# A change to a kernel

A Trainium2 kernel in raw Bass. Each change is traced through the code before it is run; then its result is given, and at the end why.

## The kernel

This version passes the check below. Parts that the changes do not touch are left out, as marked.

~~~python
from contextlib import ExitStack
import concourse.bass as bass
from concourse import mybir
F32 = mybir.dt.float32
BF16 = mybir.dt.bfloat16
I32 = mybir.dt.int32
ALU = mybir.AluOpType
ACT = mybir.ActivationFunctionType
AX = mybir.AxisListType
N = 3125
E = 100000
B = 112
NB = 28
NP = B * NB
LASTB = N - (NB - 1) * B
C = 782
LASTC = E - 127 * C
T = 896
NQ = T // 4
ROWS = 128 * T
RW = 19
D = 160
# ... lines 23 to 28 stand in the diff
        self.own, self.last = own, (own, 0)
    def wait_ge(self, sem, value):
        if value > self.seen.get(sem.name, 0):
            self.eng.wait_ge(sem, value)
            self.seen[sem.name] = value
    def wait_own(self):
        self.wait_ge(*self.last)
    def done(self, inst, sem=None):
        sem = sem or self.own
        inst.then_inc(sem, 1)
        self.count[sem.name] = self.count.get(sem.name, 0) + 1
        self.last = (sem, self.count[sem.name])
        return self.last
def gnn_program(nc, a, out):
    with ExitStack() as ctx:
        def sb(name, shape, dt=F32):
            return ctx.enter_context(nc.sbuf_tensor(name, shape, dt))
        def sem(name):
            return ctx.enter_context(nc.semaphore(name))
# ... lines 48 to 53 stand in the diff
        W = sb("W", [128, T])
        BT = sb("BT", [1, NQ], I32)
        ident = sb("ident", [128, 128])
        identb = sb("identb", [128, 128], BF16)
        iota = sb("iota", [128, B])
        iotab = sb("iotab", [128, B], BF16)
        ones = sb("ones", [128, 128])
        rmask = sb("rmask", [B, 1])
# ... lines 62 to 67 stand in the diff
        def carve(n, parts=128):
            r = AR[0:parts, cur[0]:cur[0] + n]
            cur[0] += n
            assert cur[0] <= 48840, cur[0]
            return r
        X = carve(NB * 128, B).rearrange("p (b f) -> p b f", f=128)
# ... lines 74 to 80 left out
        sort_end = cur[0]
        HT1 = carve(3 * B).rearrange("p (g n) -> p g n", g=3)
        HT2 = carve(3 * B, 33).rearrange("p (g n) -> p g n", g=3)
# ... lines 84 to 104 left out
        ring0 = cur[0]
# ... lines 106 to 123 left out
        SSQ = carve(4 * 8).rearrange("p (g n) -> p g n", g=4)
# ... lines 125 to 130 left out
        one_row = ones[0:1, 0:B]
        k = [0]
# ... lines 133 to 171 stand in the diff
        SQ = tab_flat[0:B, 0:NB * D].rearrange("p (b f) -> p b f", f=D)
        SQ128 = SQ[:, :, 0:128]
# ... lines 174 to 199 left out
        def row(v1):
# ... lines 201 to 209 left out
        s_pool = sem("s_pool")
        s_ld = [sem(f"s_ld{i}") for i in range(4)]
        s_sc = [sem(f"s_sc{i}") for i in range(8)]
        s_w = [sem(f"s_w{i}") for i in range(14)]
        s_tab = sem("s_tab")
        s_rg = [sem(f"s_rg{i}") for i in range(4)]
        s_st = [sem(f"s_st{i}") for i in range(4)]
        s_nb = [sem(f"s_nb{i}") for i in range(4)]
        s_nl = [sem(f"s_nl{i}") for i in range(4)]
        s_g = [sem(f"s_g{i}") for i in range(32)]
        s_ste = [sem(f"s_ste{i}") for i in range(4)]
        s_r2 = sem("s_r2")
        s_o = sem("s_o")
        s_vown, s_sown, s_pown = sem("s_vown"), sem("s_sown"), sem("s_pown")
        s_dve, s_act, s_pe = sem("s_dve"), sem("s_act"), sem("s_pe")
        s_tp, s_ts, s_mm, s_aev, s_dev = (sem(n) for n in ("s_tp", "s_ts", "s_mm", "s_aev", "s_dev"))
# ... lines 226 to 238 stand in the diff
                    "ga0 init0 pad0 gedge0 ga1 sum0 var0 hc0_0 hc0_1 hc0_2 hc0_3 "
# ... lines 240 to 248 stand in the diff
            i = PH.index(p)
            return NB * sum(SETS[:i]) + b * SETS[i] + s + 1 if b >= 0 else 0
        def mm_at(p, b):
            return NB * PH.index(p) + b + 1 if b >= 0 else 0
# ... lines 253 to 263 left out
        def tile_at(layer, t):
            return layer * T + t + 1 if t >= 0 else 0
        def gath_at(layer, t):
# ... lines 267 to 272 stand in the diff
            if cache.get("g") != g8 and cache.get("h") != g8:
                cache["h"], cache["vh"] = cache.get("g"), cache.get("v")
                _, vs = nc.values_load_multi_w_load_instructions(
                    BT[0:1, g8 * 4:g8 * 4 + 4], engines=[ENG[name]], min_val=0, max_val=NB,
                    skip_runtime_bounds_check_because="a sum of NB comparisons, so 0 to NB")
                cache["g"], cache["v"] = g8, vs
            return (cache["v"] if cache["g"] == g8 else cache["vh"])[j % 4]
# ... lines 280 to 323 stand in the diff
                    w.wait_ge(s_dve, DV["tw0"])
                else:
                    w.wait_ge(s_tab, 32 + 32 * (layer - 1))
                for t in range(T):
                    g = layer * T + t
                    if layer < 2:
                        if t >= 32:
                            w.wait_ge(s_sum, quad_at(layer, t // 4 - 8))
                        e.indirect_dma_start(
                            out=XJ1[:, t % 32, :], out_offset=None, in_=tabs_d[0][:, :],
                            in_offset=bass.IndirectOffsetOnAxis(ap=SRC[:, t:t + 1], axis=0)).then_inc(s_g[g % 32], 16)
                    else:
                        if t >= 32:
                            w.wait_ge(s_px, quad_at(layer - 2, t // 4 - 8))
                        e.indirect_dma_start(
                            out=XJ2[:, t % 32, :], out_offset=None, in_=tabs_d[1][:, :],
                            in_offset=bass.IndirectOffsetOnAxis(ap=SRC[:, t:t + 1], axis=0)).then_inc(s_g[g % 32], 16)
        def sync_program(e):
# ... lines 342 to 361 stand in the diff
            load(0, WE, a["w_encT"])
            load(0, BE, row(a["b_enc"]))
            load(0, WT[0:1, :], row(a["w_timeT"]))
            load(0, WT[1:2, :], row(a["b_time"]))
# ... lines 366 to 369 left out
            for l in range(2):
                w.wait_ge(s_dve, DV["henc"] if l == 0 else DV["edge0"])
# ... lines 372 to 381 left out
                w.wait_ge(s_dve, DV["henc"] if l == 0 else DV["h0_3"])
# ... lines 383 to 390 left out
                load(i, WU1v[:, 0, D:161], a["wg"][l, 0:128].unsqueeze(1))
                load(i, WU2v[0:32, 0, D:161], a["wg"][l, 128:D].unsqueeze(1))
# ... lines 393 to 400 stand in the diff
                            if g8 == 0:
                                w.wait_ge(s_dve, DV["tw0"])
                            w.wait_ge(s_ea, 2 * g8 - 6)
                            e.dma_start(RG[:, g8 % 4, :, :].rearrange("p t w -> p (t w)"),
                                        recv[:, g8 * 8 * RW:(g8 + 1) * 8 * RW]).then_inc(s_rg[g8 % 4], 16)
# ... lines 406 to 409 left out
                else:
                    for g8 in range(T // 8 + 2):
                        if g8 < T // 8:
                            read_ste(e, w, 1, g8)
                        if g8 >= 2:
                            w.wait_ge(s_nbx, 2 * (g8 - 2) + 2)
                            n0 = 2 * (g8 - 2) % 8
                            e.dma_start(nbb_d[g8 - 2], NBB[:, n0:n0 + 2, :, :].rearrange("p g k n -> p (g k n)")).then_inc(
# ... lines 418 to 424 left out
            for l in range(3):
# ... lines 426 to 438 left out
                w.wait_ge(s_dve, DV[f"ga{l}"])
                e.dma_start(TABG[B:128, :, :], WEx.unsqueeze(1).to_broadcast([16, NB + 1, 132])).then_inc(s_tab, 16)
                w.wait_ge(s_dve, DV[f"pad{l}"])
                e.dma_start(tabs_d[1].rearrange("(b p) f -> p b f", p=B), Z132).then_inc(s_tab, 16)
                for g8 in range(T // 8):
                    read_ste(e, w, l + 2, g8)
                    if l == 0 and g8 == 0:
                        for k4 in range(4):
                            w.wait_ge(s_nb[k4], 16 * (T // 8 // 4))
                    w.wait_ge(s_dve, DV[f"pad{l}"])
# ... lines 449 to 451 left out
                    n0 = 2 * g8 % 8
                    e.dma_start(NBB[:, n0:n0 + 2, :, :].rearrange("p g k n -> p (g k n)"), nbb_d[g8]).then_inc(s_nl[g8 % 4], 16)
# ... lines 454 to 457 left out
            e.dma_start(out[0:(NB - 1) * B, :].rearrange("(b p) f -> p b f", p=B), X[:, 0:NB - 1, :]).then_inc(s_o, 16)
            e.dma_start(out[(NB - 1) * B:N, :], X[0:LASTB, NB - 1, :]).then_inc(s_o, 16)
            w.wait_ge(s_o, 32)
        def read_ste(e, w, layer, g8):
            if layer == 1 and g8 == 0:
                for k4 in range(4):
                    w.wait_ge(s_st[k4], 16 * (T // 8 // 4))
# ... lines 465 to 473 left out
            e.dma_start(STE[:, g8 % 4, :], ste_d[g8]).then_inc(s_ste[g8 % 4], 16)
        def scalar_program(e):
# ... lines 476 to 489 stand in the diff
                w.wait_ge(s_mm, mm_at(p, b - 3))
                i = e.activation(ring1[:, r, :], PS[bank][:, 0:B], ACT.Copy)
                if two:
                    i = e.activation(ring2[0:32, r, :], PS[bank][0:32, 128:128 + B], ACT.Copy)
                done(i, s_ts)
            def root(x, scale, name):
                w.wait_ge(s_dve, DV[name])
                w.wait_ge(s_dve, DV["eps"])
                return e.activation(x, x, ACT.Sqrt, bias=eps[0:x.shape[0], :], scale=scale)
            w.wait_ge(s_dve, DV["ht1"])
# ... lines 500 to 503 left out
            for l in range(2):
                for b in range(-1, NB):
                    if b + 1 < NB:
                        turn_block(f"tab{l}", b + 1, 0, (b + 1) % 2, HT1, HT2, True)
                    if b >= 0:
                        w.wait_ge(s_mm, mm_at(f"tab{l}", b))
                        w.wait_ge(s_dve, DV["henc"] if l == 0 else DV[f"h0_{b // CH}"])
                        done(e.activation(Z[:, b, 0:D], PS[2 + b % 4][0:B, 0:D], ACT.Copy), s_aev)
                for j in range(-2 if l == 0 else 0, NQ + 1):
# ... lines 513 to 525 left out
                    if 0 <= j < NQ:
# ... lines 527 to 529 left out
                        for kk in range(4):
                            t = 4 * j + kk
                            w.wait_own()
                            done(e.activation(JK, PS[(t // 2) % 4][:, (t % 2) * D:(t % 2 + 1) * D], ACT.Square,
                                              accum_out=SSQ[:, j % 4, kk:kk + 1]))
                        w.wait_own()
                        done(e.activation(SSQ[:, j % 4, 4:8], SSQ[:, j % 4, 0:4], ACT.Sqrt, bias=eps[:, :], scale=1.0 / D), s_rms)
                    if 1 <= j <= NQ:
                        i = j - 1
                        if l > 0:
                            g8 = i // 2
                            w.wait_ge(s_oh, quad_at(1, i))
                            w.wait_ge(s_dve, DV["big"])
# ... lines 543 to 580 left out
            for l in range(3):
# ... lines 582 to 584 left out
                for j in range(NQ + 7):
                    def mb(t):
                        i, kk = t // 4, t % 4
# ... lines 588 to 591 left out
                    def relu(u):
# ... lines 593 to 595 left out
                        w.wait_ge(s_dve, DV[f"ga{l}"])
# ... lines 597 to 636 left out
                    if 5 <= j <= NQ + 4:
                        i = j - 5
                        w.wait_ge(s_nl[(i // 2) % 4], 16 * (l * (T // 32) + i // 8 + 1))
# ... lines 640 to 642 left out
                w.wait_ge(s_pe, PM[f"var{l}"])
                done(e.activation(RL[0:B, 0, 0:128], PS[0][0:B, 0:128], ACT.Sqrt, bias=eps[0:B, :], scale=1.0 / N), s_act)
            for b in range(-1, NB):
# ... lines 646 to 651 left out
                done(e.activation(Z128[:, b, :], PS[2 + b % 4][0:B, 0:128], ACT.Copy), s_aev)
                if b % CH == CH - 1:
                    q, lo = b // CH, b + 1 - CH
                    done(root(ssq33[:, lo:lo + CH], 1.0 / 128, f"y{q}_0"), s_act)
# ... lines 656 to 672 stand in the diff
                    turn_block("enc", b + 1, 0, X, (b + 1) % 2, False)
                if b < 0:
# ... lines 675 to 677 left out
                w.wait_ge(s_dve, DV["wenc"])
# ... lines 679 to 682 left out
            for l in range(2):
                p = f"tab{l}"
                for b in range(-1, NB):
                    if b + 1 < NB:
                        w.wait_ge(s_dve, DV["henc"] if l == 0 else DV[f"h0_{(b + 1) // CH}"])
# ... lines 688 to 698 left out
                for j in range(-2 if l == 0 else 0, NQ + 2):
# ... lines 700 to 707 left out
                    if 0 <= j < NQ:
# ... lines 709 to 715 left out
                        w.wait_ge(s_dve, DV["bt"])
# ... lines 717 to 733 left out
                for b in range(-1, NB):
                    if b + 1 < NB:
                        turn_block(p, b + 1, 0, H, (b + 1) % 2, True)
                        w.wait_ge(s_dve, DV[f"m{l}_{(b + 1) // CH}"])
# ... lines 738 to 760 left out
            for l in range(3):
# ... lines 762 to 776 left out
                for j in range(NQ + 6):
# ... lines 778 to 791 left out
                    def spread(t):
                        i, kk, bk = t // 4, t % 4, 3 + t % 2
# ... lines 794 to 836 left out
                w.wait_ge(s_dve, DV[f"sum{l}"])
# ... lines 838 to 852 left out
        def vector_program(e):
            w = Turn(e, s_vown)
            done = w.done
            def v(inst):
                w.done(inst)
            def mile(inst, name):
                _, n = w.done(inst, s_dve)
                assert n == DV[name], (n, name)
# ... lines 861 to 867 left out
            def sumsq(z3, sq, ssq, name):
                v(e.tensor_tensor(sq, z3, z3, ALU.mult))
                w.wait_own()
                mile(e.tensor_reduce(ssq, sq, AX.X, ALU.add), name)
            def inverse(ssq, name):
                w.wait_ge(s_act, AC[name])
                v(e.reciprocal(ssq, ssq))
# ... lines 875 to 958 stand in the diff
            mile(e.memset(X[:, NB - 1, :], 0.0), "xinit")
            w.wait_ge(s_w[0], 16 * 11)
            mean_free(WE.unsqueeze(1), mud[:, 0:1], 128)
# ... lines 962 to 967 left out
            mile(e.tensor_tensor(WT, WT, mud[0:2, 0:1].to_broadcast([2, 32]), ALU.subtract), "wenc")
# ... lines 969 to 981 left out
            mile(e.tensor_scalar(H, H, 0.0, None, ALU.max), "henc")
            def residual_norm(lo, name, act):
                Xc, Zc, nc_ = X[:, lo:lo + CH, :], Z128[:, lo:lo + CH, :], n33[:, lo:lo + CH]
# ... lines 985 to 995 left out
            for l in range(2):
# ... lines 997 to 1082 left out
                for q, lo in enumerate(range(0, NB, CH)):
# ... lines 1084 to 1090 left out
                    w.wait_ge(s_act, AC[f"tw{l}_{q}"])
# ... lines 1092 to 1106 left out
            for q, lo in enumerate(range(0, NB, CH)):
                Zc, Sc, nc_ = Z128[:, lo:lo + CH, :], SQ128[:, lo:lo + CH, :], n33[:, lo:lo + CH]
# ... lines 1109 to 1113 left out
                w.wait_ge(s_act, AC[f"on{q}"])
# ... lines 1115 to 1138 left out
            for l in range(3):
# ... lines 1140 to 1143 left out
                mile(e.memset(MALL, BIG), f"init{l}")
                for b in range(NB):
                    w.wait_ge(s_mm, mm_at(p, b))
# ... lines 1147 to 1153 stand in the diff
                    if 5 <= j <= NQ + 4:
                        i = j - 5
                        w.wait_ge(s_gp, quad_at(l, i))
# ... lines 1157 to 1282 left out
        def _(e):
            gpsimd_program(e)
        @block.scalar
        def _(e):
            scalar_program(e)
        @block.tensor
        def _(e):
            tensor_program(e)
        @block.vector
        def _(e):
            vector_program(e)
        @block.sync
        def _(e):
# ... lines 1296 to 1327 left out
~~~

## The check

Each version is built for the chip and then run in the instruction-level simulator with its race detector on. The run must end, and the outputs must be finite and agree with the reference within bounds. A version can fail by a data race, a semaphore race, a deadlock, NaN or inf, wrong values, a read of memory that it has not written, or a refusal by the build. The simulator fills memory that was never written with NaN and refuses most reads of bytes that still belong to an earlier tile.

## Change 1, to the kernel above

~~~diff
--- before.py
+++ after.py
@@ -23,6 +23,20 @@
 BIG = -float(2 ** 100)
 LN_EPS = 1e-5
 CH = 7
+KD = 56
+PART = 132
+PARTS = [(q, q * PART, min((q + 1) * PART, C)) for q in (4, 5, 0, 1, 2, 3)]
+SEL = float(2 ** 20)
+def sort_groups():
+    return [(q, c, min(c + 4, hi)) for q, lo, hi in PARTS for c in range(lo, hi, 4)]
+SG = sort_groups()
+NSG = len(SG)
+NPAD = PARTS[0][2] - PARTS[0][1] + PARTS[1][2] - PARTS[1][1]
+ORDER = [c for _, lo, hi in SG for c in range(lo, hi)]
+TILES = [0]
+for _, lo, hi in SG:
+    TILES.append(TILES[-1] + hi - lo)
+LOADS = [(lo, min(lo + 16, hi)) for _, a, hi in PARTS for lo in range(a, hi, 16)]
 class Turn:
     def __init__(self, eng, own):
         self.eng, self.seen, self.count = eng, {}, {}
@@ -48,6 +62,7 @@
         rec_d = nc.dram_tensor("rec_d", (ROWS + 128, RW), F32).ap()
         ste_d = nc.dram_tensor("ste_d", (T // 8, 128, 1024), F32).ap()
         nbb_d = nc.dram_tensor("nbb_d", (T // 8, 128, 8 * B), BF16).ap()
+        key_d = nc.dram_tensor("key_d", (2, C, 128), BF16).ap()
         tabs_d = [nc.dram_tensor("ptab_d", (NP, D), F32).ap(), nc.dram_tensor("gtab_d", (NP, 132), F32).ap()]
         SRC = sb("SRC", [128, T], I32)
         DL = sb("DL", [128, T])
@@ -62,6 +77,7 @@
         padc = sb("padc", [B, 1])
         eps = sb("eps", [128, 1])
         bigc = sb("bigc", [128, 1])
+        mone = sb("mone", [128, 1])
         AR = sb("AR", [128, 48840])
         PS = [ctx.enter_context(nc.psum_tensor(f"PS{i}", [128, 512], F32)) for i in range(8)]
         cur = [0]
@@ -133,39 +149,46 @@
         def tmp(n, parts=128):
             r = AR[0:parts, k[0]:k[0] + n]
             k[0] += n
-            assert k[0] <= sort_end
+            assert k[0] <= ring0, (k[0], ring0)
             return r
-        EA = tmp(C * 16)
+        HC = C // 2
+        EA = tmp(HC * 16)
         REC = AR[:, ring0:ring0 + C * RW]
+        rowi = AR[:, ring0 + C * RW:ring0 + C * RW + C].bitcast(I32)
+        BC = AR[0:112, ring0 + C * (RW + 1):ring0 + C * (RW + 1) + 2048].bitcast(BF16).rearrange("p (g n) -> p g n", g=2)
+        e0 = ring0 + C * (RW + 1) + 2048
+        tio, tb = AR[0:1, e0:e0 + NQ], AR[0:1, e0 + NQ:e0 + 2 * NQ]
         dsti = tmp(C).bitcast(I32)
         srci = tmp(C).bitcast(I32)
         wraw = tmp(C)
         dstf = tmp(C)
-        pos = tmp(C)
-        bacc = tmp(C)
-        ga = tmp(C)
-        gb = tmp(C)
-        mk = tmp(C)
-        sc = tmp(C)
-        eidx = tmp(C)
-        rowi = AR[:, ring0 + C * RW:ring0 + C * RW + C].bitcast(I32)
-        onesC = tmp(C)
-        PADT = tmp(T // 16 * RW)
+        hii = tmp(C).bitcast(I32)
+        hib = tmp(C // 2).bitcast(BF16)
+        lob = tmp(C // 2).bitcast(BF16)
+        padadd = tmp(NPAD)
+        PADT = tmp(T // 32 * RW)
         LT = tmp(128)
-        CG = tmp(NB + 1)
-        CN = tmp(NB)
+        NEG = tmp(64).bitcast(BF16)
+        onesb = tmp(KD // 2).bitcast(BF16)
+        iop, iot = tmp(1), tmp(1)
+        HS = tmp(KD, KD)
+        SB = tmp(KD, KD)
+        TOT = tmp(KD)
+        OFF = tmp(KD)
+        CN, NT, TE, BS = tmp(NB), tmp(NB), tmp(NB), tmp(NB)
         NTi = tmp(NB).bitcast(I32)
-        NT = tmp(NB)
-        TE = tmp(NB)
-        OFF = tmp(NB)
-        BS = tmp(NB)
-        tio = tmp(NQ, 1)
-        tb = tmp(NQ, 1)
+        onesN = tmp(NB)
+        KT = AR[:, e0 + 2 * NQ:e0 + 2 * NQ + 256].bitcast(BF16).rearrange("p (g w n) -> p g w n", g=2, w=2)
+        RHS = tmp(3 * KD, 112).rearrange("p (g n) -> p g n", g=3)
+        OTR = tmp(3 * 512, 112).rearrange("p (g n) -> p g n", g=3)
+        EQR = tmp(2 * 256).bitcast(BF16).rearrange("p (g n) -> p g n", g=2)
+        OH = [tmp(112 * PART // 2).bitcast(BF16).rearrange("p (k c) -> p k c", k=112) for _ in range(2)]
+        POSF, POSG = tmp(16), tmp(16)
+        posi, lane, tile_ = tmp(16).bitcast(I32), tmp(16).bitcast(I32), tmp(16).bitcast(I32)
         RECv = REC.rearrange("p (c w) -> p c w", w=RW)
         RECi = REC.bitcast(I32).rearrange("p (c w) -> p c w", w=RW)
         PADv = PADT.rearrange("p (t w) -> p t w", w=RW)
         recv = rec_d[0:ROWS, :].rearrange("(p t) w -> p (t w)", p=128)
-        CUTS = ((0, 80), (80, 280), (280, C))
         REC2 = AR[:, ring0:ring0 + T * RW]
         R2 = REC2.rearrange("p (t w) -> p t w", w=RW)
         R2i = REC2.bitcast(I32).rearrange("p (t w) -> p t w", w=RW)
@@ -226,13 +249,16 @@
         s_sum, s_rms, s_ut, s_vt, s_wt, s_scat, s_acc = (
             sem(n) for n in ("s_sum", "s_rms", "s_ut", "s_vt", "s_wt", "s_scat", "s_acc"))
         s_oh, s_ea, s_turn, s_ste_ev, s_nbx = (sem(n) for n in ("s_oh", "s_ea", "s_turn", "s_ste_ev", "s_nbx"))
+        s_tr, s_tev, s_key, s_ot, s_gm, s_eq, s_cv, s_hs, s_xp, s_xr, s_row, s_koh, s_hp = (
+            sem(n) for n in ("s_tr", "s_tev", "s_key", "s_ot", "s_gm", "s_eq", "s_cv", "s_hs", "s_xp", "s_xr", "s_row", "s_koh", "s_hp"))
+        s_bc = [sem(f"s_bc{i}") for i in range(2)]
         s_e, s_relu, s_att, s_lin, s_hi, s_spread, s_mb = (
             sem(n) for n in ("s_e", "s_relu", "s_att", "s_lin", "s_hi", "s_spread", "s_mb"))
         s_tree, s_mn, s_r1, s_gp, s_arg, s_p, s_px, s_oh2, s_scat2, s_acc2, s_stb = (
             sem(n) for n in ("s_tree", "s_mn", "s_r1", "s_gp", "s_arg", "s_p", "s_px", "s_oh2", "s_scat2", "s_acc2", "s_stb"))
         def places(names):
             return {n: i + 1 for i, n in enumerate(names.split())}
-        DV = places("eps big identb iotab ht1 padea cn bt row0 rec0 row1 rec1 row2 rec2 tinit xinit wenc sumsq0 sumsq1 henc "
+        DV = places("eps big identb padea keys neg dl hs sb iotab bt ht1 tinit xinit wenc sumsq0 sumsq1 henc "
                     "w0 wu0 tw0 edge0 m0_0 m0_1 m0_2 m0_3 us0_0 h0_0 us0_1 h0_1 us0_2 h0_2 us0_3 h0_3 "
                     "w1 wu1 edge1 m1_0 m1_1 m1_2 m1_3 us1_0 h1_0 us1_1 h1_1 us1_2 h1_2 us1_3 h1_3 "
                     "on0 x0_0 x0_1 on1 x1_0 x1_1 on2 x2_0 x2_1 on3 x3_0 x3_1 "
@@ -240,9 +266,10 @@
                     "init1 pad1 gedge1 ga2 sum1 var1 hc1_0 hc1_1 hc1_2 hc1_3 "
                     "init2 pad2 gedge2 sum2 var2 hc2_0 hc2_1 hc2_2 hc2_3 "
                     "y0_0 y0_1 y1_0 y1_1 y2_0 y2_1 y3_0 y3_1")
-        AC = places("ea rms0 rms1 us0_0 tw0_0 us0_1 tw0_1 us0_2 tw0_2 us0_3 tw0_3 us1_0 tw1_0 us1_1 tw1_1 us1_2 tw1_2 us1_3 tw1_3 "
+        AC = places("rec1 rec0 rms0 rms1 us0_0 tw0_0 us0_1 tw0_1 us0_2 tw0_2 us0_3 tw0_3 us1_0 tw1_0 us1_1 tw1_1 us1_2 tw1_2 us1_3 tw1_3 "
                     "on0 x0 on1 x1 on2 x2 on3 x3 sd0 sd1 sd2 y0 y1 y2 y3")
-        PM = places("rank tot mu0 var0 mu1 var1 mu2 var2")
+        PM = places("tot cinit mu0 var0 mu1 var1 mu2 var2")
+        PL = places("ident0 ones ident iota dsti srci wraw padt0 padt1 padt lt0 lt rhs0 rhs iop pad0 pad tio onesb onesN rmask0 rmask padc0 padc")
         PH = ("enc", "tab0", "upd0", "tab1", "upd1", "out", "gat0", "gat1", "gat2", "fin")
         SETS = [2 if p in ("upd0", "upd1") else 1 for p in PH]
         def tp_at(p, b, s=0):
@@ -267,6 +294,10 @@
             return 16 * ((layer * T + t) // 32 + 1)
         def ste_at(layer, g8):
             return 16 * (((layer - 1) * (T // 8) + g8) // 4 + 1)
+        def load_of(c):
+            return next(i for i, (lo, hi) in enumerate(LOADS) if lo <= c < hi)
+        def groups_up_to(i):
+            return sum(1 for _, lo, _ in SG if load_of(lo) <= i)
         ENG = {"vector": mybir.EngineType.DVE, "tensor": mybir.EngineType.PE}
         def block_of(cache, name, j):
             g8 = j // 4
@@ -280,44 +311,58 @@
         def gpsimd_program(e):
             w = Turn(e, s_pool)
             done = w.done
-            done(e.memset(ident[:, :], 0.0))
-            done(e.memset(ones[:, :], 1.0))
-            w.wait_ge(s_pool, 1)
-            done(e.affine_select(out=ident[:, :], in_=ident[:, :], compare_op=ALU.not_equal, fill=1.0,
-                                 base=0, pattern=[[-1, 128]], channel_multiplier=1))
-            done(e.iota(iota[:, :], [[1, B]], base=0, channel_multiplier=0, allow_small_or_imprecise_dtypes=True))
-            done(e.memset(dsti, 4000))
-            done(e.memset(srci, 0))
-            done(e.memset(wraw, 0.0))
-            done(e.memset(PADT, 0.0))
-            w.wait_own()
-            done(e.memset(PADv[:, :, 1:2], -1.0))
-            w.wait_own()
-            done(e.memset(PADv.bitcast(I32)[:, :, 0:1], N))
-            done(e.iota(eidx, [[1, C]], base=0, channel_multiplier=C, allow_small_or_imprecise_dtypes=True))
-            done(e.memset(LT, 1.0))
-            w.wait_own()
-            done(e.affine_select(out=LT, in_=LT, compare_op=ALU.is_gt, fill=0.0, base=0,
-                                 pattern=[[1, 128]], channel_multiplier=-1))
-            done(e.iota(tio, [[1, NQ]], base=0, channel_multiplier=0, allow_small_or_imprecise_dtypes=True))
-            done(e.memset(onesC, 1.0))
-            done(e.memset(rmask[:, :], 1.0))
-            w.wait_own()
-            done(e.affine_select(out=rmask[:, :], in_=rmask[:, :], compare_op=ALU.is_gt, fill=0.0, base=LASTB,
-                                 pattern=[[0, 1]], channel_multiplier=-1))
-            done(e.memset(padc[:, :], 0.0))
-            w.wait_own()
-            done(e.affine_select(out=padc[:, :], in_=padc[:, :], compare_op=ALU.is_gt, fill=BIG, base=LASTB,
-                                 pattern=[[0, 1]], channel_multiplier=-1))
-            w.wait_ge(s_act, AC["ea"])
-            w.wait_ge(s_ld[3], 16 * 16)
-            for n, (c0, c1) in enumerate(CUTS):
-                w.wait_ge(s_dve, DV[f"rec{n}"])
-                for c in range(c0, c1):
-                    w.wait_ge(s_sc[c % 8], 16 * (c // 8))
-                    e.indirect_dma_start(
-                        out=rec_d[:, :], out_offset=bass.IndirectOffsetOnAxis(ap=rowi[:, c:c + 1], axis=0),
-                        in_=REC[:, c * RW:(c + 1) * RW], in_offset=None).then_inc(s_sc[c % 8], 16)
+            def mile(inst, name):
+                _, n = w.done(inst)
+                assert n == PL[name], (n, name)
+            mile(e.memset(ident[:, :], 0.0), "ident0")
+            mile(e.memset(ones[:, :], 1.0), "ones")
+            w.wait_ge(s_pool, PL["ident0"])
+            mile(e.affine_select(out=ident[:, :], in_=ident[:, :], compare_op=ALU.not_equal, fill=1.0,
+                                 base=0, pattern=[[-1, 128]], channel_multiplier=1), "ident")
+            mile(e.iota(iota[:, :], [[1, B]], base=0, channel_multiplier=0, allow_small_or_imprecise_dtypes=True), "iota")
+            mile(e.memset(dsti, 4000), "dsti")
+            mile(e.memset(srci, 0), "srci")
+            mile(e.memset(wraw, 0.0), "wraw")
+            mile(e.memset(PADT, 0.0), "padt0")
+            w.wait_own()
+            mile(e.memset(PADv[:, :, 1:2], -1.0), "padt1")
+            w.wait_own()
+            mile(e.memset(PADv.bitcast(I32)[:, :, 0:1], N), "padt")
+            mile(e.memset(LT, 1.0), "lt0")
+            w.wait_own()
+            mile(e.affine_select(out=LT, in_=LT, compare_op=ALU.is_gt, fill=0.0, base=0,
+                                 pattern=[[1, 128]], channel_multiplier=-1), "lt")
+            mile(e.memset(RHS, 0.0), "rhs0")
+            w.wait_own()
+            mile(e.affine_select(out=RHS, in_=RHS, compare_op=ALU.not_equal, fill=SEL, base=-KD,
+                                 pattern=[[0, 3], [-1, KD]], channel_multiplier=1), "rhs")
+            mile(e.iota(iop, [[1, 1]], base=0, channel_multiplier=1, allow_small_or_imprecise_dtypes=True), "iop")
+            mile(e.iota(padadd, [[1, NPAD]], base=ROWS - E + PARTS[0][1], channel_multiplier=C, allow_small_or_imprecise_dtypes=True), "pad0")
+            w.wait_own()
+            mile(e.affine_select(out=padadd, in_=padadd, compare_op=ALU.is_ge, fill=0.0, base=PARTS[0][1] - E,
+                                 pattern=[[1, NPAD]], channel_multiplier=C), "pad")
+            mile(e.iota(tio, [[1, NQ]], base=0, channel_multiplier=0, allow_small_or_imprecise_dtypes=True), "tio")
+            mile(e.memset(onesb, 1.0), "onesb")
+            mile(e.memset(onesN, 1.0), "onesN")
+            mile(e.memset(rmask[:, :], 1.0), "rmask0")
+            w.wait_own()
+            mile(e.affine_select(out=rmask[:, :], in_=rmask[:, :], compare_op=ALU.is_gt, fill=0.0, base=LASTB,
+                                 pattern=[[0, 1]], channel_multiplier=-1), "rmask")
+            mile(e.memset(padc[:, :], 0.0), "padc0")
+            w.wait_own()
+            mile(e.affine_select(out=padc[:, :], in_=padc[:, :], compare_op=ALU.is_gt, fill=BIG, base=LASTB,
+                                 pattern=[[0, 1]], channel_multiplier=-1), "padc")
+            w.wait_ge(s_dve, DV["dl"])
+            w.wait_ge(s_act, AC["rec1"])
+            w.wait_ge(s_ld[3], 16 * 32)
+            for n, c in enumerate(ORDER):
+                if n == NPAD:
+                    w.wait_ge(s_act, AC["rec0"])
+                w.wait_ge(s_row, n // 16 + 1)
+                w.wait_ge(s_sc[n % 8], 16 * (n // 8))
+                e.indirect_dma_start(
+                    out=rec_d[:, :], out_offset=bass.IndirectOffsetOnAxis(ap=rowi[:, n:n + 1], axis=0),
+                    in_=REC[:, c * RW:(c + 1) * RW], in_offset=None).then_inc(s_sc[n % 8], 16)
             for layer in range(5):
                 if layer < 2:
                     w.wait_ge(s_tab, 16 * (layer + 1))
@@ -342,20 +387,30 @@
             w = Turn(e, s_o)
             def load(i, dst, src):
                 e.dma_start(dst, src).then_inc(s_w[i], 16)
-            w.wait_ge(s_pool, 5)
+            w.wait_ge(s_pool, PL["dsti"])
             e.dma_start(dsti[0:127, :], a["dst"][0:127 * C].rearrange("(p c) -> p c", c=C)).then_inc(s_ld[0], 16)
             e.dma_start(dsti[127:128, 0:LASTC], a["dst"][127 * C:E].rearrange("(p c) -> p c", p=1)).then_inc(s_ld[0], 16)
-            w.wait_ge(s_pool, 6)
+            w.wait_ge(s_pool, PL["srci"])
             e.dma_start(srci[0:127, :], a["src"][0:127 * C].rearrange("(p c) -> p c", c=C)).then_inc(s_ld[1], 16)
             e.dma_start(srci[127:128, 0:LASTC], a["src"][127 * C:E].rearrange("(p c) -> p c", p=1)).then_inc(s_ld[1], 16)
-            w.wait_ge(s_pool, 7)
+            w.wait_ge(s_pool, PL["wraw"])
             e.dma_start(wraw[0:127, :], a["ew"][0:127 * C].rearrange("(p c) -> p c", c=C)).then_inc(s_ld[1], 16)
             e.dma_start(wraw[127:128, 0:LASTC], a["ew"][127 * C:E].rearrange("(p c) -> p c", p=1)).then_inc(s_ld[1], 16)
-            w.wait_ge(s_pool, 10)
-            for i in range(16):
-                e.dma_start(recv[:, i * (T // 16) * RW:(i + 1) * (T // 16) * RW], PADT).then_inc(s_ld[3], 16)
+            for i, c0 in enumerate(range(0, C, 128)):
+                c1 = min(c0 + 128, C)
+                w.wait_ge(s_tev, i + 1)
+                for h in range(2):
+                    e.dma_start(key_d[h, c0:c1, :], KT[0:c1 - c0, i % 2, h, :]).then_inc(s_key, 16)
+            w.wait_ge(s_key, 16 * 14)
+            for i, (c0, c1) in enumerate(LOADS):
+                if i >= 2:
+                    w.wait_ge(s_ot, groups_up_to(i - 2))
+                for h in range(2):
+                    e.dma_start(BC[h * KD:(h + 1) * KD, i % 2, 0:(c1 - c0) * 128],
+                                key_d[h, c0:c1, :].rearrange("c p -> (c p)").unsqueeze(0).to_broadcast(
+                                    [KD, (c1 - c0) * 128])).then_inc(s_bc[i % 2], 16)
             w.wait_ge(s_dve, DV["xinit"])
-            w.wait_ge(s_ld[3], 16 * 16)
+            w.wait_ge(s_ld[3], 16 * 32)
             load(0, X[:, 0:NB - 1, :], a["x"][0:(NB - 1) * B, :].rearrange("(b p) f -> p b f", p=B))
             load(0, X[0:LASTB, NB - 1, :], a["x"][(NB - 1) * B:N, :])
             load(0, trow[0:1, 0:N], a["tvec"].unsqueeze(0))
@@ -393,8 +448,8 @@
                 load(i, WU2v[32:33, 0, 0:D], row(a["bu"][l]))
                 load(i, WU2v[32:33, 0, D:161], a["bg"][l:l + 1, :])
                 if l == 0:
-                    for c in range(C - 8, C):
-                        w.wait_ge(s_sc[c % 8], 16 * (c // 8 + 1))
+                    for n in range(C - 8, C):
+                        w.wait_ge(s_sc[n % 8], 16 * (n // 8 + 1))
                     e.dma_start(REC2, recv, max_dma_last_dim=16384).then_inc(s_r2, 16)
                     for g8 in range(T // 8 + 3):
                         if g8 < T // 8:
@@ -476,14 +531,51 @@
             w = Turn(e, s_sown)
             done = w.done
             eav = a["ea"].rearrange("n w -> (n w)")
+            eam = eav[0:127 * C * 16].rearrange("(p c) -> p c", p=127)
+            eal = eav[127 * C * 16:E * 16].rearrange("(p c) -> p c", p=1)
+            def half(h):
+                n = min(HC, LASTC - h * HC) * 16
+                e.dma_start(EA[0:127, :], eam[:, h * HC * 16:(h + 1) * HC * 16]).then_inc(s_ld[2], 16)
+                e.dma_start(EA[127:128, 0:n], eal[:, h * HC * 16:h * HC * 16 + n]).then_inc(s_ld[2], 16)
+            def to_rec(h):
+                return e.activation(RECv[:, h * HC:(h + 1) * HC, 3:19], EA.rearrange("p (c w) -> p c w", w=16), ACT.Copy)
             w.wait_ge(s_dve, DV["padea"])
-            e.dma_start(EA[0:127, :], eav[0:127 * C * 16].rearrange("(p c) -> p c", p=127)).then_inc(s_ld[2], 16)
-            e.dma_start(EA[127:128, 0:LASTC * 16], eav[127 * C * 16:E * 16].rearrange("(p c) -> p c", p=1)).then_inc(s_ld[2], 16)
+            half(1)
+            w.wait_ge(s_pool, PL["padt"])
+            for i in range(32):
+                e.dma_start(recv[:, i * (T // 32) * RW:(i + 1) * (T // 32) * RW], PADT).then_inc(s_ld[3], 16)
+            for i, c0 in enumerate(range(0, C, 128)):
+                nc_ = min(128, C - c0)
+                w.wait_ge(s_tr, i + 1)
+                if i >= 2:
+                    w.wait_ge(s_key, 32 * (i - 1))
+                done(e.activation(KT[0:nc_, i % 2, :, :],
+                                  PS[6 + i % 2][0:nc_, 0:128].bitcast(BF16).rearrange("p (h n) -> p h n", h=2), ACT.Copy), s_tev)
             w.wait_ge(s_ld[1], 64)
             e.activation(RECi[:, :, 0], srci, ACT.Copy)
             e.activation(RECv[:, :, 2], wraw, ACT.Copy)
             w.wait_ge(s_ld[2], 32)
-            done(e.activation(RECv[:, :, 3:19], EA.rearrange("p (c w) -> p c w", w=16), ACT.Copy), s_act)
+            done(to_rec(1), s_act)
+            w.wait_ge(s_act, AC["rec1"])
+            half(0)
+            w.wait_ge(s_pool, PL["rhs"])
+            for g in range(NSG + 1):
+                if g < NSG:
+                    nt = TILES[g + 1] - TILES[g]
+                    w.wait_ge(s_gm, g + 1)
+                    if g >= 2:
+                        w.wait_ge(s_xp, TILES[g - 1])
+                    done(e.activation(EQR[:, g % 2, 0:nt * 128], PS[4 + g % 2][:, 0:nt * 128], ACT.Relu, bias=mone[:, 0:1]), s_eq)
+                if g >= 1:
+                    for n in range(TILES[g - 1], TILES[g]):
+                        if n == 0:
+                            w.wait_ge(s_pe, PM["cinit"])
+                        w.wait_ge(s_hs, n)
+                        w.wait_ge(s_xp, n - 2)
+                        done(e.activation(RHS[0:KD, n % 3, :], PS[3][0:KD, 0:KD], ACT.Copy), s_cv)
+                if g == 16:
+                    w.wait_ge(s_ld[2], 64)
+                    done(to_rec(0), s_act)
             def turn_block(p, b, s, bank, ring1, ring2, two):
                 r = b % 3
                 w.wait_ge(s_tp, tp_at(p, b, s))
@@ -656,17 +748,61 @@
         def tensor_program(e):
             w = Turn(e, s_pown)
             done = w.done
-            w.wait_ge(s_dve, DV["cn"])
-            w.wait_ge(s_pool, 13)
-            done(e.matmul(PS[0][:, 0:NB], LT, CN, start=True, stop=True), s_pe)
-            done(e.matmul(PS[1][:, 0:NB], ones[:, :], CN, start=True, stop=True), s_pe)
+            w.wait_ge(s_dve, DV["identb"])
+            w.wait_ge(s_dve, DV["keys"])
+            for i, c0 in enumerate(range(0, C, 128)):
+                nc_ = min(128, C - c0)
+                w.wait_ge(s_tev, i - 1)
+                e.transpose(PS[6 + i % 2][0:nc_, 0:64].bitcast(BF16), lob[:, c0:c0 + nc_], identb[:, :])
+                done(e.transpose(PS[6 + i % 2][0:nc_, 64:128].bitcast(BF16), hib[:, c0:c0 + nc_], identb[:, :]), s_tr)
+            for q in range(6):
+                lo, hi = q * PART, min((q + 1) * PART, C)
+                w.wait_ge(s_koh, q + 1)
+                for c in range(lo, hi):
+                    x = e.matmul(PS[0][0:KD, 0:KD], OH[q % 2][:, 0:KD, c - lo], OH[q % 2][:, KD:112, c - lo],
+                                 start=(c == 0), stop=(c == C - 1))
+                done(x, s_hp)
+            w.wait_ge(s_dve, DV["hs"])
+            w.wait_ge(s_pool, PL["lt"])
+            e.matmul(PS[1][0:KD, 0:KD], LT[0:KD, 0:KD], HS, start=True, stop=True)
+            done(e.matmul(PS[2][:, 0:KD], ones[0:KD, :], HS, start=True, stop=True), s_pe)
+            w.wait_ge(s_dve, DV["sb"])
+            done(e.matmul(PS[3][0:KD, 0:KD], ident[0:KD, 0:KD], SB, start=True, stop=True), s_pe)
+            w.wait_ge(s_pool, PL["onesb"])
+            for g in range(NSG + 1):
+                if g < NSG:
+                    nt = TILES[g + 1] - TILES[g]
+                    o = PS[4 + g % 2]
+                    w.wait_ge(s_ot, g + 1)
+                    w.wait_ge(s_eq, g - 1)
+                    for kk in range(nt):
+                        x = OTR[:, g % 3, kk * 128:(kk + 1) * 128]
+                        e.matmul(o[:, kk * 128:(kk + 1) * 128], x, x, start=True, stop=False, skip_group_check=True)
+                    done(e.matmul(o[:, 0:nt * 128].rearrange("p (k n) -> p k n", k=nt), identb[:, :],
+                                  NEG.unsqueeze(1).to_broadcast([128, nt, 128]), start=False, stop=True, skip_group_check=True), s_gm)
+                if g >= 1:
+                    i = g - 1
+                    q, c0, _ = SG[i]
+                    buf = q % 2
+                    w.wait_ge(s_koh, q + 1 if q >= 4 else q + 7)
+                    for n in range(TILES[i], TILES[i + 1]):
+                        kk = n - TILES[i]
+                        c = c0 + kk - q * PART
+                        w.wait_ge(s_cv, n + 1)
+                        done(e.matmul(PS[3][0:KD, 0:KD], OH[buf][:, 0:KD, c], OH[buf][:, KD:112, c],
+                                      start=False, stop=True, skip_group_check=True), s_hs)
+                        w.wait_ge(s_xr, n // 8 - 1)
+                        o = PS[1 + (n // 8) % 2][:, (n % 8) * KD:(n % 8 + 1) * KD]
+                        e.matmul(o, OTR[:, i % 3, kk * 128:(kk + 1) * 128], RHS[:, n % 3, :], start=True, stop=False, skip_group_check=True)
+                        w.wait_ge(s_eq, i + 1)
+                        done(e.matmul(o, EQR[:, i % 2, kk * 128:(kk + 1) * 128], onesb, start=False, stop=True, skip_group_check=True), s_xp)
             def turn_block(p, b, s, src, bank, two):
                 w.wait_ge(s_ts, tp_at(p, b - 2, s))
                 i = e.transpose(PS[bank][:, 0:B], src[:, b, 0:128], ident[0:B, 0:B])
                 if two:
                     i = e.transpose(PS[bank][0:32, 128:128 + B], src[:, b, 128:D], ident[0:B, 0:B])
                 done(i, s_tp)
-            w.wait_ge(s_pool, 3)
+            w.wait_ge(s_pool, PL["ident"])
             w.wait_ge(s_w[0], 16 * 11)
             for b in range(-1, NB):
                 if b + 1 < NB:
@@ -875,84 +1011,124 @@
                 w.wait_own()
             mile(e.memset(eps[:, :], LN_EPS), "eps")
             mile(e.memset(bigc[:, :], BIG), "big")
-            w.wait_ge(s_pool, 3)
+            v(e.memset(mone[:, :], -1.0))
+            w.wait_ge(s_pool, PL["ident"])
             mile(e.tensor_copy(identb[:, :], ident[:, :]), "identb")
-            w.wait_ge(s_pool, 4)
-            mile(e.tensor_copy(iotab[:, :], iota[:, :]), "iotab")
-            mile(e.memset(HT2[32:33, :, :], 1.0), "ht1")
-            mile(e.memset(EA[96:128, LASTC * 16:C * 16], 0.0), "padea")
+            mile(e.memset(EA[96:128, (LASTC - HC) * 16:HC * 16], 0.0), "padea")
             w.wait_ge(s_ld[0], 32)
             v(e.tensor_copy(dstf, dsti))
-            v(e.memset(bacc, 0.0))
-            v(e.memset(pos, 0.0))
-            for b in range(NB + 1):
-                w.wait_own()
-                v(e.tensor_scalar(ga, dstf, float(B * b), 0.0, ALU.is_ge, ALU.add, accum_out=CG[:, b:b + 1]))
-            w.wait_own()
-            mile(e.tensor_tensor(CN, CG[:, 0:NB], CG[:, 1:NB + 1], ALU.subtract), "cn")
+            w.wait_own()
+            v(e.tensor_scalar(hii, dstf, 4681.0, 2048.0, ALU.mult, ALU.add))
+            w.wait_own()
+            v(e.tensor_scalar(hii, hii, 18, None, ALU.arith_shift_right))
+            w.wait_own()
+            v(e.tensor_scalar(hii, hii, KD - 1, None, ALU.min))
+            w.wait_own()
+            v(e.tensor_copy(hib, hii))
+            mile(e.scalar_tensor_tensor(lob, hii, -float(KD), dstf, ALU.mult, ALU.add), "keys")
+            w.wait_own()
+            def onehots(n):
+                q = n % 6
+                lo, hi = q * PART, min((q + 1) * PART, C)
+                if 2 <= n < 6:
+                    w.wait_ge(s_hp, n - 1)
+                elif n >= 6:
+                    i = n - 6
+                    w.wait_ge(s_hs, sum(b - a_ for _, a_, b in PARTS[0:i + 1]))
+                for kk in range(112):
+                    x = e.tensor_scalar(OH[q % 2][:, kk, 0:hi - lo], (lob if kk < KD else hib)[:, lo:hi], float(kk % KD), None, ALU.is_equal)
+                done(x, s_koh)
+            for n in range(2):
+                onehots(n)
+            w.wait_ge(s_pool, PL["lt"])
+            mile(e.tensor_scalar(NEG, LT, -1.0, 2.0, ALU.add, ALU.mult), "neg")
+            w.wait_ge(s_pool, PL["iop"])
+            v(e.tensor_scalar(iot, iop, float(KD), -float(KD), ALU.is_ge, ALU.mult))
+            w.wait_own()
+            v(e.tensor_tensor(iop, iop, iot, ALU.add))
+            v(e.tensor_scalar(hii, hii, 1, None, ALU.arith_shift_right))
+            w.wait_own()
+            mile(e.scalar_tensor_tensor(RECv[:, :, 1], hii, -float(B), dstf, ALU.mult, ALU.add), "dl")
+            for n in range(2, 6):
+                onehots(n)
+            w.wait_ge(s_hp, 6)
+            mile(e.tensor_copy(HS, PS[0][0:KD, 0:KD]), "hs")
             w.wait_ge(s_pe, PM["tot"])
-            v(e.tensor_scalar(NTi, PS[1][:, 0:NB], 511.0, None, ALU.add))
+            v(e.tensor_copy(TOT, PS[2][:, 0:KD]))
+            w.wait_own()
+            T2 = TOT.rearrange("p (b k) -> p b k", k=2)
+            O2 = OFF.rearrange("p (b k) -> p b k", k=2)
+            v(e.tensor_tensor(CN, T2[:, :, 0], T2[:, :, 1], ALU.add))
+            w.wait_own()
+            v(e.tensor_scalar(NTi, CN, 511.0, None, ALU.add))
             w.wait_own()
             v(e.tensor_scalar(NTi, NTi, 9, None, ALU.arith_shift_right))
             w.wait_own()
             v(e.tensor_copy(NT, NTi))
             w.wait_own()
-            w.wait_ge(s_pool, 15)
-            v(e.tensor_tensor_scan(TE, onesC[:, 0:NB], NT, 0.0, ALU.mult, ALU.add))
+            w.wait_ge(s_pool, PL["onesN"])
+            v(e.tensor_tensor_scan(TE, onesN, NT, 0.0, ALU.mult, ALU.add))
             w.wait_own()
             v(e.tensor_tensor(BS, TE, NT, ALU.subtract))
             w.wait_own()
-            v(e.scalar_tensor_tensor(OFF, BS, 512.0, PS[0][:, 0:NB], ALU.mult, ALU.add))
+            v(e.tensor_scalar(O2[:, :, 0], BS, 512.0, None, ALU.mult))
+            w.wait_own()
+            v(e.tensor_tensor(O2[:, :, 1], O2[:, :, 0], T2[:, :, 0], ALU.add))
+            w.wait_own()
+            mile(e.tensor_tensor(SB, PS[1][0:KD, 0:KD], OFF[0:KD, :], ALU.add), "sb")
+            def placed(n1):
+                n0 = (n1 - 1) // 16 * 16
+                m = n1 - n0
+                w.wait_own()
+                v(e.tensor_scalar(posi[:, 0:m], POSF[:, 0:m], -SEL, None, ALU.add))
+                w.wait_own()
+                v(e.tensor_scalar(lane[:, 0:m], posi[:, 0:m], 127, None, ALU.bitwise_and))
+                v(e.tensor_scalar(tile_[:, 0:m], posi[:, 0:m], 7, None, ALU.arith_shift_right))
+                w.wait_own()
+                p = min(NPAD - n0, m)
+                if p > 0:
+                    v(e.scalar_tensor_tensor(POSG[:, 0:m], lane[:, 0:m], float(T), tile_[:, 0:m], ALU.mult, ALU.add))
+                    w.wait_own()
+                    w.wait_ge(s_pool, PL["pad"])
+                    v(e.tensor_tensor(POSG[:, 0:p], POSG[:, 0:p], padadd[:, n0:n0 + p], ALU.add))
+                    w.wait_own()
+                    done(e.tensor_copy(rowi[:, n0:n1], POSG[:, 0:m]), s_row)
+                else:
+                    done(e.scalar_tensor_tensor(rowi[:, n0:n1], lane[:, 0:m], float(T), tile_[:, 0:m], ALU.mult, ALU.add), s_row)
+            for g in range(NSG + 3):
+                if g < NSG:
+                    q, c0, c1 = SG[g]
+                    i = load_of(c0)
+                    x0 = (c0 - LOADS[i][0]) * 128
+                    w.wait_ge(s_bc[i % 2], 32 * (i // 2 + 1))
+                    if g >= 3:
+                        w.wait_ge(s_xp, TILES[g - 2])
+                    done(e.tensor_scalar(OTR[:, g % 3, 0:(c1 - c0) * 128], BC[:, i % 2, x0:x0 + (c1 - c0) * 128], iop[0:112, :], None, ALU.is_equal), s_ot)
+                if g in (48, 81, 114, 147):
+                    onehots(6 + (48, 81, 114, 147).index(g))
+                if g >= 3:
+                    for m in range(TILES[g - 3] // 8, -(-TILES[g - 2] // 8)):
+                        n1 = min(8 * m + 8, C)
+                        if n1 <= TILES[g - 2]:
+                            w.wait_ge(s_xp, n1)
+                            done(e.tensor_reduce(POSF[:, 8 * (m % 2):8 * (m % 2) + n1 - 8 * m],
+                                                 PS[1 + m % 2][:, 0:(n1 - 8 * m) * KD].rearrange("p (k n) -> p k n", n=KD), AX.X, ALU.max), s_xr)
+                            if n1 == C or m % 2:
+                                placed(n1)
+            w.wait_own()
+            w.wait_ge(s_pool, PL["iota"])
+            mile(e.tensor_copy(iotab[:, :], iota[:, :]), "iotab")
+            w.wait_ge(s_pool, PL["tio"])
             v(e.memset(tb, 0.0))
             for b in range(NB):
                 w.wait_own()
                 v(e.scalar_tensor_tensor(tb, tio, TE[0:1, b:b + 1], tb, ALU.is_ge, ALU.add))
             w.wait_own()
             mile(e.tensor_copy(BT[:, :], tb), "bt")
-            for n, (c0, c1) in enumerate(CUTS):
-                d_, ga_, gb_, mk_, sc_, pos_, bacc_, one_, row_, idx_ = (
-                    x[:, c0:c1] for x in (dstf, ga, gb, mk, sc, pos, bacc, onesC, rowi, eidx))
-                gg = [ga_, gb_]
-                w.wait_own()
-                v(e.tensor_scalar(ga_, d_, 0.0, None, ALU.is_ge))
-                for b in range(NB):
-                    lo, hi = gg[b % 2], gg[(b + 1) % 2]
-                    w.wait_own()
-                    v(e.tensor_scalar(hi, d_, float(B * (b + 1)), None, ALU.is_ge))
-                    w.wait_own()
-                    v(e.tensor_tensor(mk_, lo, hi, ALU.subtract))
-                    w.wait_own()
-                    v(e.tensor_tensor_scan(sc_, one_, mk_, OFF[:, b:b + 1], ALU.mult, ALU.add))
-                    after = w.last
-                    v(e.scalar_tensor_tensor(bacc_, mk_, float(B * b), bacc_, ALU.mult, ALU.add))
-                    w.wait_ge(*after)
-                    if c1 < C:
-                        v(e.tensor_copy(OFF[:, b:b + 1], sc_[:, c1 - c0 - 1:c1 - c0]))
-                        w.wait_own()
-                    v(e.scalar_tensor_tensor(sc_, sc_, -1.0, mk_, ALU.add, ALU.mult))
-                    w.wait_own()
-                    v(e.tensor_tensor(pos_, pos_, sc_, ALU.add))
-                mi, ti = ga_.bitcast(I32), gb_.bitcast(I32)
-                w.wait_own()
-                v(e.tensor_copy(row_, pos_))
-                w.wait_own()
-                v(e.tensor_scalar(mi, row_, 127, None, ALU.bitwise_and))
-                v(e.tensor_scalar(ti, row_, 7, None, ALU.arith_shift_right))
-                w.wait_own()
-                v(e.scalar_tensor_tensor(pos_, mi, float(T), ti, ALU.mult, ALU.add))
-                w.wait_own()
-                w.wait_ge(s_pool, 11)
-                v(e.tensor_scalar(mk_, idx_, float(E), None, ALU.is_ge))
-                w.wait_own()
-                v(e.scalar_tensor_tensor(sc_, idx_, float(ROWS - E), mk_, ALU.add, ALU.mult))
-                w.wait_own()
-                v(e.tensor_tensor(pos_, pos_, sc_, ALU.add))
-                w.wait_own()
-                mile(e.tensor_copy(row_, pos_), f"row{n}")
-                mile(e.tensor_tensor(RECv[:, c0:c1, 1], d_, bacc_, ALU.subtract), f"rec{n}")
-            w.wait_own()
-            w.wait_ge(s_act, AC["ea"])
-            w.wait_ge(s_ld[3], 256)
+            mile(e.memset(HT2[32:33, :, :], 1.0), "ht1")
+            w.wait_own()
+            w.wait_ge(s_act, AC["rec0"])
+            w.wait_ge(s_ld[3], 16 * 32)
             v(e.memset(trow, 1.0))
             w.wait_own()
             mile(e.memset(trow[0:1, N:NP], 0.0), "tinit")
@@ -1147,7 +1323,7 @@
                     done(e.tensor_tensor(Z132[:, b, :], PS[2 + b % 2][0:B, 0:132], BLb, ALU.add), s_dev)
                     done(e.tensor_tensor(TABG[0:B, b, :], PS[4 + b % 2][0:B, 0:132], BRb, ALU.add), s_dev)
                 w.wait_own()
-                w.wait_ge(s_pool, 19)
+                w.wait_ge(s_pool, PL["padc"])
                 mile(e.tensor_scalar(Z132[:, NB - 1, 128:132], Z132[:, NB - 1, 128:132], padc[:, :], None, ALU.add), f"pad{l}")
                 cv, cs = {}, {}
                 for j in range(NQ + 7):
~~~

### Trace

1. The hunks, in order:
- Constants: PARTS, SG, TILES, ORDER, LOADS.
- `key_d` in DRAM, `mone`, and a new tmp layout below `ring0`. The assert now uses `ring0`.
- New semaphores, and new DV, AC, PM and PL place lists.
- GpSimd: named milestones and scatters in ORDER.
- Sync: key stores from `KT` on `s_key`, broadcast loads to `BC` on `s_bc[0..1]`, pad counts.
- Scalar: EA in halves, pad stores, KT evacuation (`s_tev`), EQR, RHS copies.
- Tensor: transposes into PS[6..7], histogram in PS[0], PS[1..3], Gram tiles in PS[4..5], positions in PS[1..2].
- Vector: keys, one-hots, placement.

2. Counts. PARTS sizes are 132, 122, 132, 132, 132, 132, so NPAD=254 and C=782. Groups are 33+31+4·33=196. The DV order eps, big, identb, padea, keys, neg, dl, hs, sb, iotab, bt, ht1, tinit matches the code. The PL list matches the 24 GpSimd instructions. `s_row` gets 49 increments, and the last wait is 781//16+1=49. The final scatter waits give 97 for n=774 and 98 for n=776, which are the full counts. These close.

3. Is the space enough? The tmp total is about 29172 words. The ring side takes 782·20+2048+448+256=18392 words, so `ring0` must lie in 29172..30448. Its carves are left out, so nothing is concluded.

4. Are the keys exact? 3124·4681+2048 stays below 2^24. For 56k the shifted value is k, because 8k≤2048; for 56k+55 it stays k. Padding 4000 clamps to hi 55 and gives lo 920, which matches no lane. Closed.

5. Do the one-hot buffers hold? `onehots(6)` refills slot 0 after `s_hs`≥132 (part 4 done). At g=81 the wait is 254, at 114 it is 386, at 147 it is 518. Tensor waits `q + 1 if q >= 4 else q + 7`, so 5, 6, 7, 8 and onward. Part 0 starts at group 64, after its refill at 48. Closed.

6. Can the main loop deadlock? At g=3 vector needs `s_xp`≥TILES[1]=4, done in tensor's trip 1. That trip needs `s_ot` 2, `s_cv` 4 and `s_eq` 1. Scalar's trip 1 copies n=0..3 with `s_hs`≥n and `s_xp`≥n-2, both met by earlier tensor tiles. For the position banks, tile 16 waits `s_xr`≥1, and vector reduces tiles 0..7 at g=4. In the last trips group 195 ends at 782, and m=97 is taken once, at g=198. No cycle appears.

7. Is KT safe to rewrite? Sync, for each i: `w.wait_ge(s_tev, i + 1)`, then two stores from slot i%2, each `.then_inc(s_key, 16)`. Scalar, before writing block i: `if i >= 2: w.wait_ge(s_key, 32 * (i - 1))`.
- At i=2 the wait is 32 and is meant for block 0's two stores, which read slot 0.
- By then `s_tev` is 2, so sync may also have issued block 1's two stores. Nothing makes sync wait for block 0's stores first. Up to 64 increments are on the way.
- The value 32 can therefore be made partly or wholly by block 1's increments while block 0 still reads slot 0.
- At i=3 the wait is 64 with blocks 1 and 2 possibly in flight; at i=6 it is 160 with 192 possible.

8. Does queue order rescue step 7? The Trainium skill's DMA page says DMA completion is not FIFO per issuing engine, and that two DMAs in flight on one semaphore can satisfy a wait before the first has landed. Sync's other waits do not cover it either: `s_tev` concerns ScalarE only. The final `s_key` wait of 16·14=224 is the full total and is sound, but it comes after the slot reuse. By contrast `s_bc[i % 2]` has one semaphore per slot, and `s_ot` for LOADS i-2 separates its uses. The finding stands on `s_key`.

9. Is the Gram tile accumulated? For kk=0..3, each `matmul(o[:, kk*128...], x, x, start=True, stop=False)` goes into one 2 KiB bank. One matmul with NEG over all 512 columns follows with `start=False`. The skill's PSUM page says that a starting matmul clears the written bits of the whole bank in its quadrants. After kk=3 only columns 384..511 keep their bits. NEG adds there and overwrites columns 0..383 with 0 or -2. `Relu(x-1)` then gives 0, so tiles 0, 1 and 2 of a full group get no rank.

10. Consequence of step 9: two edges of one destination in the same 128-edge tile take the same record row, so one record is lost. With 128 draws from 3125 nodes that is about 2.6 pairs a tile. On a chip the results would be wrong. The position matmuls start and close one tile before the next, so they escape this. PS[3] starts once and then accumulates, also sound.

11. The remaining halves of EA: half(1) is read before `rec1`, and half(0) is issued only after that milestone. The `s_ld[2]` waits of 32 and 64 are each all that was issued. Scatters before n=254 need only columns ≥528, covered by rec1. Closed.

12. Weighing: the `s_key` wait is met first, early in the sort, and a race detector should object to increments from different unordered stores meeting it. The bank-wide clear would surface later. The forecast is a semaphore race, with wrong values as the second candidate.

Verdict before the run: it fails with a semaphore race (chance of passing: 6 in 100).

### Result

The version failed with a semaphore race.

~~~text
SemaphoreRace: Activation (I-17833) waits for semaphore $207 s_key >= 32, which can be met by SP (I-167088) (incremented it to 16), SP (I-167089) (incremented it to 32) and also by SP (I-167091) (incremented it to 48), SP (I-167092) (incremented it to 64): on hardware the wait may pass after either.
~~~

## Trying a fix

Step 7: Activation's wait for `s_key` >= 32, before refilling slot 0, can be met by block 0's SP stores (16, 32) or helped by block 1's (48, 64). Each slot needs its own count. Step 9's repeated `start=True` is mended too.

~~~diff
--- before.py
+++ after.py
@@ -250,6 +250,7 @@
             sem(n) for n in ("s_sum", "s_rms", "s_ut", "s_vt", "s_wt", "s_scat", "s_acc"))
         s_oh, s_ea, s_turn, s_ste_ev, s_nbx = (sem(n) for n in ("s_oh", "s_ea", "s_turn", "s_ste_ev", "s_nbx"))
-        s_tr, s_tev, s_key, s_ot, s_gm, s_eq, s_cv, s_hs, s_xp, s_xr, s_row, s_koh, s_hp = (
-            sem(n) for n in ("s_tr", "s_tev", "s_key", "s_ot", "s_gm", "s_eq", "s_cv", "s_hs", "s_xp", "s_xr", "s_row", "s_koh", "s_hp"))
+        s_tr, s_tev, s_ot, s_gm, s_eq, s_cv, s_hs, s_xp, s_xr, s_row, s_koh, s_hp = (
+            sem(n) for n in ("s_tr", "s_tev", "s_ot", "s_gm", "s_eq", "s_cv", "s_hs", "s_xp", "s_xr", "s_row", "s_koh", "s_hp"))
+        s_key = [sem(f"s_key{i}") for i in range(2)]
         s_bc = [sem(f"s_bc{i}") for i in range(2)]
         s_e, s_relu, s_att, s_lin, s_hi, s_spread, s_mb = (
@@ -401,6 +402,7 @@
                 w.wait_ge(s_tev, i + 1)
                 for h in range(2):
-                    e.dma_start(key_d[h, c0:c1, :], KT[0:c1 - c0, i % 2, h, :]).then_inc(s_key, 16)
-            w.wait_ge(s_key, 16 * 14)
+                    e.dma_start(key_d[h, c0:c1, :], KT[0:c1 - c0, i % 2, h, :]).then_inc(s_key[i % 2], 16)
+            w.wait_ge(s_key[0], 32 * 4)
+            w.wait_ge(s_key[1], 32 * 3)
             for i, (c0, c1) in enumerate(LOADS):
                 if i >= 2:
@@ -549,5 +551,5 @@
                 w.wait_ge(s_tr, i + 1)
                 if i >= 2:
-                    w.wait_ge(s_key, 32 * (i - 1))
+                    w.wait_ge(s_key[i % 2], 32 * (i // 2))
                 done(e.activation(KT[0:nc_, i % 2, :, :],
                                   PS[6 + i % 2][0:nc_, 0:128].bitcast(BF16).rearrange("p (h n) -> p h n", h=2), ACT.Copy), s_tev)
@@ -778,5 +780,5 @@
                     for kk in range(nt):
                         x = OTR[:, g % 3, kk * 128:(kk + 1) * 128]
-                        e.matmul(o[:, kk * 128:(kk + 1) * 128], x, x, start=True, stop=False, skip_group_check=True)
+                        e.matmul(o[:, kk * 128:(kk + 1) * 128], x, x, start=(kk == 0), stop=False, skip_group_check=True)
                     done(e.matmul(o[:, 0:nt * 128].rearrange("p (k n) -> p k n", k=nt), identb[:, :],
                                   NEG.unsqueeze(1).to_broadcast([128, nt, 128]), start=False, stop=True, skip_group_check=True), s_gm)
~~~

Block i waits for 32·(i//2) on its slot, all that was issued there; block i's stores follow through `s_tev`. Seven blocks end at 128 and 96. One more semaphore is needed. In the Gram bank, only kk=0 clears the bits, later tiles overwrite clear columns, and NEG then adds everywhere. The risk left is another fault that the early stop hid, in the long sort or behind left-out carves that share its space. Chance of passing: 77 in 100.

The patched version passed the check.

The pass confirms that one `s_key` semaphore per slot removes the reported race. The patch cures it: both slots and the overlap of their stores stay, and no part of the change is given up. The `start=(kk == 0)` hunk is right by the written-bit rule, but no run tested it alone, so the pass does not show that the old line would have failed. The patched version was not run on a chip.

## Why change 1 failed

The deciding rule is on the Trainium skill's DMA page: completion is not FIFO per issuing engine, and with two DMAs in flight on one semaphore the later one's increments can fill the count. Before the change there was no `KT` ring and no `key_d` store, so no such slot needed guarding.

A chip is exposed too: the activation could overwrite `KT` while block 0's stores still read it, sending wrong keys to `key_d` (not run).

The trace in hindsight. Steps 7 and 8 decided it; their counts of 32 against 64, 64 with blocks 1 and 2, and 160 against 192 hold.
Step 3 is false: "The tmp total is about 29172 words". The printed sizes sum to 29428, so `ring0` must lie in 29428..30448; its carves are left out, and the patched version keeps the same layout.
Steps 9 and 10 name a second fault that the failing run did not reach. By the skill's PSUM page, each of the up to four `start=True` matmuls clears the bits that the earlier ones set. In the patched version only the first Gram matmul of a group starts the bank, so the NEG matmul adds to every tile. Step 10's 2.6 pairs (8128/3125) assumes uniform destinations, a guess because the inputs are not printed. That the values would have failed is not run.

To carry over. When a change adds a double-buffered store ring on one completion semaphore, count the increments that may be in flight at each slot-reuse wait; if another slot's stores can supply all or part of the value in place of the old slot's, the wait does not prove that the old slot was read.
